# A change to a kernel

A Trainium2 kernel in raw Bass. Each change is traced through the code before it is run; then its result is given, and at the end why.

## The inputs

From the reference program:

~~~python
kernel_name = 'mk_decoder_postln_d1_seqx_r4_be45d5'
~~~

The reference program's inputs, by name, type and shape:

~~~text
x: float32 [16, 256, 256]
ctx_1024: float32 [16, 256, 256]
mask_BxS2_bk0: bool [16, 256]
L0_attn_W_in: float32 [2064, 256]
L0_attn_b_in: float32 [2064]
L0_attn_in_ln_w: float32 [256]
L0_attn_in_ln_b: float32 [256]
L0_attn_W_out: float32 [256, 512]
L0_attn_out_ln_w: float32 [256]
L0_attn_out_ln_b: float32 [256]
L0_attn_smear_factor: float32 [16]
L0_attn_log_scale: float32 [16]
L0_xattn_g1: float32 [256]
L0_xattn_b1: float32 [256]
L0_xattn_g2: float32 [256]
L0_xattn_b2: float32 [256]
L0_xattn_Wq: float32 [256, 1024]
L0_xattn_Wkv: float32 [256, 2048]
L0_xattn_Wout: float32 [1024, 256]
L0_ffn_Wr: float32 [256, 8]
L0_ffn_br: float32 [8]
L0_ffn_W1: float32 [8, 256, 1024]
L0_ffn_b1: float32 [8, 1024]
L0_ffn_W2: float32 [8, 1024, 256]
L0_ffn_b2: float32 [8, 256]
~~~

## The kernel

This version passes the check below. Parts that the changes do not touch are left out, as marked.

~~~python
from contextlib import ExitStack
import numpy as np
import concourse.bass as bass
from concourse import mybir
F32 = mybir.dt.float32
F32R = mybir.dt.float32r
U8 = mybir.dt.uint8
I32 = mybir.dt.int32
U32 = mybir.dt.uint32
ALU = mybir.AluOpType
ACT = mybir.ActivationFunctionType
AX_X = mybir.AxisListType.X
P = 128
B, S, D = 16, 256, 256
TC = S // P
KC = D // P
EPS = 1e-5
HEADS = 16
DH_A = 32
D_EXP = HEADS * DH_A
EC = D_EXP // P
HPC = P // DH_A
# ... lines 23 to 25 left out
INNER = HEADS * DH_X
XC = INNER // P
N_KEYS = 2 * S
NC = N_KEYS // P
PX_RING = 8
X_SCALE = 1.0 / float(np.sqrt(DH_X))
MASKED = -1.0e30
E, F, TOP = 8, 1024, 2
T = B * S
# ... lines 35 to 48 left out
class Signal:
    def __init__(self, sem, per, start=None):
        self.sem, self.per = sem, per
        self.start = per if start is None else start
    def at(self, b, n):
# ... lines 54 to 60 stand in the diff
    with stack:
        def sem(name):
            return stack.enter_context(nc.semaphore(name))
        def sig(name, per, start=None):
            return Signal(sem(name), per, start)
        def keep(name, shape, dt=F32):
            return stack.enter_context(nc.sbuf_tensor(name, shape, dt))
        passed = {e: sem(f"passed_{e}") for e in ("pool", "dve", "sp")}
        ident = keep("ident", [P, P])
        gates = keep("gates", [P, B + 1, TC, TOP])
        counts = keep("counts", [P, E])
        with ExitStack() as inner:
            def half(name, shape):
                return inner.enter_context(nc.sbuf_tensor(name, shape, F32))
            vx = half("x_vx", [P, NC, INNER])
            pt = half("x_pt", [P, PX_RING, N_KEYS])
            wkv_s = vx[:].rearrange("p (k h) n -> p k (h n)", k=KC)
            wq_s = pt[:, 0:KC * INNER // N_KEYS, :].rearrange("p (k h) n -> p k (h n)", k=KC)
            wox = half("wox", [P, XC, D])
            wr_s = half("wr_s", [P, KC, E])
            col = half("col", [P, 28])
# ... lines 82 to 96 stand in the diff
        def bank(name):
            return stack.enter_context(nc.psum_tensor(name, [P, 512], F32))
        win_s = wkv_s
        win_hi = sb("win_hi", [P, KC, 4 * D_EXP], F32R)
        win_lo = sb("win_lo", [P, KC, 4 * D_EXP], F32R)
# ... lines 102 to 106 left out
        onw, onb = row[:, 0:256], row[:, 256:512]
# ... lines 108 to 110 left out
        q_scale = sb("q_scale", [P, EC])
        q_bias = sb("q_bias", [P, EC])
# ... lines 113 to 118 left out
        x_raw = sb("x_raw", [P, TC, D])
        zx = sb("zx", [P, TC, D])
        xn_t = sb("xn_t", [P, KC, S])
        xn_hi = sb("xn_hi", [P, KC, S], F32R)
        xn_lo = sb("xn_lo", [P, KC, S], F32R)
# ... lines 124 to 131 left out
        q_hi = sb("q_hi", [P, EC, S], F32R)
        q_lo = sb("q_lo", [P, EC, S], F32R)
        k_hi = sb("k_hi", [P, EC, S], F32R)
        k_lo = sb("k_lo", [P, EC, S], F32R)
# ... lines 136 to 141 stand in the diff
        prob = sb("prob", [P, PROB_RING, 3 * P])
        low = sb("low", [P, HEADS, TC])
        den = sb("den", [P, HEADS, TC])
        rden = sb("rden", [P, EC, TC])
        rden_wide = sb("rden_wide", [P, TC, EC, DH_A])
        scaled_silu = sb("scaled_silu", [P, S])
# ... lines 148 to 156 stand in the diff
        mv = sb("mv", [P, len(LNS), TC, 2])
        var_eps = sb("var_eps", [P, len(LNS), TC])
        rstd = sb("rstd", [P, len(LNS), TC])
        proj = [bank(f"proj{i}") for i in range(2)]
        score = [bank(f"score{i}") for i in range(2)]
        ptb = [bank(f"ptb{i}") for i in range(2)]
        av = [bank(f"av{i}") for i in range(2)]
# ... lines 164 to 172 stand in the diff
            apart_ = [sig(f"{name}{n}", max(k for k, g in zip(NTH, (0, 1, 1)) if g == n)) for n in range(2)]
# ... lines 174 to 180 stand in the diff
        pos_steps, p_half_ready = sig("pos_steps", 4), sig("p_half_ready", 2)
        q_split, k_split = sig("q_split", 2), sig("k_split", 2)
        out_used = sig("out_used", 1)
        silu_ready = sig("silu_ready", 1, 0)
        score_filled, score_taken = sig("score_filled", HEADS), sig("score_taken", HEADS)
# ... lines 186 to 191 stand in the diff
        N_CONSTS, N_VCONSTS, N_IN, N_LATE = 10, 8 + KC, 16 * (9 + 2 * EC), 16 * 4
        xn_hi_ready, xn_split = sig("xn_hi_ready", 1), sig("xn_split", 1)
        def gate_columns(w, k):
# ... lines 195 to 200 stand in the diff
            def rows_of(nb):
                return x[nb].rearrange("(c p) d -> p c d", p=P)
            def pass_wait(s, value):
                sp.wait_ge(s.sem, value)
                sp.sem_inc(passed["sp"], 1)
            def spread_to(parts, g, sources):
# ... lines 207 to 230 stand in the diff
            w_in_rows = w_in_t.rearrange("(k p) n -> p k n", p=P)
            sp.dma_start(win_s, w_in_rows[:, :, 0:4 * D_EXP]).then_inc(in_weights, 16)
            sp.dma_start(win_y[:], w_in_rows[:, :, 4 * D_EXP:W_COLS]).then_inc(in_weights, 16)
            sp.dma_start(x_again[:], rows_of(0)).then_inc(again_loaded.sem, 16)
            sp.wait_ge(consts, N_CONSTS)
            sp.dma_start(list_dram[0:JUNK, :].rearrange("(p n) a -> p (n a)", p=P), no_token[:].rearrange("p n a -> p (n a)")).then_inc(list_zeroed, 16)
# ... lines 237 to 244 stand in the diff
            sp.dma_start(wr_s[:], wr.rearrange("(k p) n -> p k n", p=P)).then_inc(late_weights, 16)
# ... lines 246 to 259 stand in the diff
            sp.wait_ge(x_loaded.sem, x_loaded.at(B, 16))
            for g in range(HPC):
                sp.wait_ge(parts_loaded[g].sem, parts_loaded[g].at(B - 1, parts_loaded[g].per))
        @block.gpsimd
        def _(pool):
            pool.memset(ident[:], 0.0).then_inc(consts, 1)
# ... lines 266 to 281 left out
            def reciprocal_root(b, ln):
                pool.wait_ge(stats_ready[ln].sem, stats_ready[ln].at(b, NTH[ln]))
                pool.sem_inc(passed["pool"], 1)
                pool.tensor_scalar(var_eps[:, ln, :], mv[:, ln, :, 1], EPS, None, ALU.add).then_inc(var_ready[ln].sem, 1)
                pool.wait_ge(var_ready[ln].sem, var_ready[ln].at(b, NTH[ln]))
                pool.tensor_tensor(rstd[:, ln, :], var_eps[:, ln, :], minus_half[:], ALU.pow).then_inc(rstd_ready[ln].sem, 1)
            def low_q(b):
                for n in range(2):
                    m = slice(2 * n, 2 * n + 2)
                    f = QP + n
                    pool.wait_ge(proj_taken[f % 2].sem, proj_taken[f % 2].at(b, f // 2 + 1))
                    pool.tensor_tensor(q_lo[:, m, :], q_t[:, m, :], q_hi[:, m, :].bitcast(F32), ALU.subtract).then_inc(q_split.sem, 1)
            def low_k(b):
                for n in range(2):
                    m = slice(2 * n, 2 * n + 2)
                    pool.wait_ge(k_hi_ready.sem, k_hi_ready.at(b, n + 1))
# ... lines 298 to 324 stand in the diff
            for hh in range(HPC):
                act.dma_start(smls[DH_A * hh:DH_A * (hh + 1), :],
                              heads_rows[hh:hh + 1, 0:2 * EC].broadcast_to([DH_A, 2 * EC])).then_inc(in_weights, 16)
# ... lines 328 to 338 left out
            def taken(ins, f):
                ins.then_inc(proj_taken[f % 2].sem, 1)
            def filled(b, f):
                act.wait_ge(proj_filled.sem, proj_filled.at(b, f + 1))
            def exps(b, u):
# ... lines 344 to 349 left out
            def take_transposed(b, u):
                act.wait_ge(pt_filled.sem, pt_filled.at(b, u + 1))
                act.wait_ge(av_done.sem, av_done.at(b, u // EC - 1))
                nc.scalar.copy(pt[:, u % PT_RING, :], ptb[u % 2][:, 0:3 * P]).then_inc(pt_taken[u % 2].sem, 1)
            def take_xt(b):
                filled(b, XT)
                for k in range(KC):
                    ins = nc.scalar.activation(xn_t[:, k, :], proj[XT % 2][:, k * S:(k + 1) * S], ACT.Identity,
                                               bias=inb[:, k:k + 1], scale=inw[:, k:k + 1])
                taken(ins, XT)
                act.wait_ge(proj_taken[XT % 2].sem, proj_taken[XT % 2].at(b, XT // 2 + 1))
                nc.scalar.copy(xn_hi[:], xn_t[:]).then_inc(xn_hi_ready.sem, 1)
# ... lines 362 to 380 stand in the diff
                for i in range(2):
                    m = 2 * n + i
                    ins = nc.scalar.activation(k_prev[:, m, 1:S + 1], proj[f % 2][:, i * S:(i + 1) * S], ACT.Identity,
                                               bias=bk[:, m:m + 1], scale=smear[:, m:m + 1])
                ins.then_inc(k_prev_ready.sem, 1)
            def high_k(b, n):
                f = KP + n
                act.wait_ge(proj_taken[f % 2].sem, proj_taken[f % 2].at(b, f // 2 + 1))
                nc.scalar.copy(k_hi[:, 2 * n:2 * n + 2, :], k_t[:, 2 * n:2 * n + 2, :]).then_inc(k_hi_ready.sem, 1)
            def tanh_p(b, n):
                f = PP + n
                act.wait_ge(p_half_ready.sem, p_half_ready.at(b, n + 1))
                act.wait_ge(silu_ready.sem, silu_ready.at(b, 1))
                for i in range(2):
                    m = 2 * n + i
                    ins = nc.scalar.activation(p_tanh[:, m, :], proj[f % 2][:, i * S:(i + 1) * S], ACT.Tanh,
                                               bias=half_bp[:, m:m + 1], scale=0.5)
                taken(ins, f)
            def take_output(c):
                def part(b):
                    filled(b, WO + c)
                    act.wait_ge(out_used.sem, out_used.at(b - 1, 1))
                    taken(nc.scalar.copy(out_s[:, c, :], proj[(WO + c) % 2][:, 0:D]), WO + c)
                return part
            def projections(b):
# ... lines 406 to 432 stand in the diff
        def _(dve):
            def apart(signal, value):
                dve.wait_ge(signal.sem, value)
                dve.sem_inc(passed["dve"], 1)
            def filled(b, f):
                dve.wait_ge(proj_filled.sem, proj_filled.at(b, f + 1))
            def taken(ins, f):
# ... lines 440 to 445 stand in the diff
                ins = dve.tensor_copy(q_parts[3 * DH_A:P, g, :, :],
                                      own_rows[3 * DH_A:P, g, :].unsqueeze(2).broadcast_to([P - 3 * DH_A, EC, S]))
            ins.then_inc(consts_v, 1)
            dve.wait_ge(consts_a, 2)
            dve.wait_ge(in_weights, N_IN)
            dve.tensor_scalar(unsmear[:], smear[:], -0.5, 0.5, ALU.mult, ALU.add).then_inc(consts_v, 1)
# ... lines 452 to 459 left out
            dve.wait_ge(consts_v, 6)
            dve.tensor_scalar(smear[:], smear[:], 0.5, 0.5, ALU.mult, ALU.add)
            dve.tensor_tensor(q_bias[:], bq, q_scale[:], ALU.mult)
            dve.tensor_tensor(k_prev[:, :, 0], unsmear[:], bk, ALU.mult).then_inc(consts_v, 1)
            for k in range(KC):
                dve.wait_ge(consts_a, 2 + k + 1)
# ... lines 466 to 480 stand in the diff
                ins.then_inc(half_stats[ln].sem, 1)
                apart(half_stats[ln], half_stats[ln].at(b, NTH[ln]))
                for c in range(TC):
                    ins = dve.bn_aggr(mv[:, ln, c, :], stat[:, ln, c, :])
                ins.then_inc(stats_ready[ln].sem, 1)
            def normalise(ln, out, src, c):
                return dve.tensor_scalar(out, src, mv[:, ln, c, 0:1], rstd[:, ln, c:c + 1], ALU.subtract, ALU.mult)
# ... lines 488 to 506 stand in the diff
                dve.tensor_copy(pos_parts[0:HEADS, :], pos[:]).then_inc(pos_steps.sem, 1)
                dve.wait_ge(pos_steps.sem, pos_steps.at(b, 3))
                dve.tensor_tensor(pos_parts[32:32 + HEADS, :], pos[:], pos_parts[0:HEADS, :].bitcast(F32),
                                  ALU.subtract).then_inc(pos_steps.sem, 1)
            def take_k(b, n):
# ... lines 512 to 521 left out
            def half_p(b, n):
# ... lines 523 to 529 left out
            def gate(b, g):
                if g == 0:
                    filled(b, WO + 1)
                dve.wait_ge(gated.sem, gated.at(b, g))
                dve.wait_ge(av_done.sem, av_done.at(b, g + 1))
# ... lines 535 to 547 stand in the diff
                dve.wait_ge(proj_taken[f % 2].sem, proj_taken[f % 2].at(b - 1, f // 2 + 1))
                dve.scalar_tensor_tensor(out=silu_p, in0=p_tanh[:], scalar=1.0, in1=p_half[:],
                                         op0=ALU.add, op1=ALU.mult).then_inc(silu_ready.sem, 1)
            def masked_scores(b, u):
                apart(pt_filled, pt_filled.at(b, u - PROB_RING + 1))
# ... lines 553 to 558 left out
            def one_over_sums(b, g):
                dve.wait_ge(exp_ready.sem, exp_ready.at(b, EC * (g + 1)))
                dve.reciprocal(rden[:], den[:, EC * g:EC * (g + 1), :]).then_inc(rden_known.sem, 1)
            def widen(b, g):
                dve.wait_ge(rden_known.sem, rden_known.at(b, g + 1))
                dve.wait_ge(av_done.sem, av_done.at(b, g))
                dve.tensor_copy(rden_wide[:], rden[:].rearrange("p m c -> p c m").unsqueeze(3).broadcast_to([P, TC, EC, DH_A])).then_inc(rden_ready.sem, 1)
            def out_stats(b):
# ... lines 567 to 629 stand in the diff
                pe.wait_ge(proj_taken[f % 2].sem, proj_taken[f % 2].at(b, f // 2))
                return proj[f % 2]
            def in_sbuf(b, f):
                pe.wait_ge(proj_taken[f % 2].sem, proj_taken[f % 2].at(b, f // 2 + 1))
# ... lines 634 to 645 left out
            def x_transposed(b):
                bk_ = free(b, XT)
                pe.wait_ge(zx_ready.sem, zx_ready.at(b, 1))
                for k in range(KC):
                    for c in range(TC):
                        ins = transpose(bk_[:, k * S + c * P:k * S + (c + 1) * P], zx[:, c, k * P:(k + 1) * P], ident[:])
                full(ins)
            def project_y(b):
                bk_ = free(b, YP)
                in_sbuf(b, XT)
# ... lines 656 to 662 stand in the diff
                if i == 1:
                    full(ins)
            def chunks_of(f0, col0):
                return [lambda b, m=m: chunk(b, f0 + m // 2, m % 2, col0 + m * P) for m in range(EC)]
# ... lines 667 to 670 left out
            def scores(b, u):
# ... lines 672 to 678 left out
                ins.then_inc(score_filled.sem, 1)
            def transposes(b, u):
                pe.wait_ge(pt_taken[u % 2].sem, pt_taken[u % 2].at(b, u // 2))
                pe.wait_ge(exp_ready.sem, exp_ready.at(b, u + 1))
                for i in range(3):
                    ins = transpose(ptb[u % 2][:, i * P:(i + 1) * P], prob[:, u % PROB_RING, i * P:(i + 1) * P], ident[:])
# ... lines 685 to 692 stand in the diff
                    transpose(av[g % 2][:, S + c * P:S + (c + 1) * P], rden_wide[:, c, :, :].rearrange("p m d -> p (m d)"), ident[:])
                for k in range(2):
                    pe.wait_ge(pt_taken[k].sem, pt_taken[k].at(b, 2 * g + 2))
# ... lines 696 to 702 left out
            def output(c):
                def part(b):
                    pe.wait_ge(gated.sem, gated.at(b - 1, HPC))
                    bk_ = free(b, WO + c)
                    full(project(bk_[:, 0:D], lambda k: gated_t[:, k, c * P:(c + 1) * P], lambda k: wo[:, k, :], EC))
                return part
            for g in range(HPC):
                ins = matmul(av[g // 2][:, (g % 2) * S:(g % 2 + 1) * S], ident[:], causal[:], start=True, stop=True)
            ins.then_inc(av_done.sem, 1)
            for m in range(EC):
# ... lines 713 to 750 stand in the diff
                part(B)
def cross_phase(nc, sem, passed, sig, ctx_in, mask, x1_dram, x2_dram, list_dram, ident, vx, pt, wq_s, wkv_s, wox, wr_s, col, row,
                gates, counts):
    FILLS = 26
# ... lines 755 to 759 left out
    LNS = LN_LAT, LN_CTX, LN_X2 = range(3)
    UNITS = 2 * HEADS
    PROB_RING = 6
    QUADS = HEADS // 4
    with ExitStack() as stack:
        def sb(name, shape, dt=F32):
            return stack.enter_context(nc.sbuf_tensor("x_" + name, shape, dt))
        def bank(name):
            return stack.enter_context(nc.psum_tensor("x_" + name, [P, 512], F32))
        def signal(name, per, start=None):
# ... lines 770 to 772 left out
        before = sb("before", [P, P])
# ... lines 774 to 792 left out
        q_hi = sb("q_hi", [P, XC, S], F32R)
        q_lo = sb("q_lo", [P, XC, S], F32R)
        whole = sb("whole", [P, WHOLES, 2 * S])
        k_hi = sb("k_hi", [P, XC, N_KEYS], F32R)
        k_lo = sb("k_lo", [P, XC, N_KEYS], F32R)
        prob = sb("prob", [P, PROB_RING, N_KEYS])
        low = sb("low", [P, UNITS])
        den = sb("den", [P, UNITS])
# ... lines 801 to 806 left out
        mv = sb("mv", [P, len(LNS), TC, 2])
        var_eps = sb("var_eps", [P, len(LNS), TC])
        rstd = sb("rstd", [P, len(LNS), TC])
# ... lines 810 to 829 left out
        proj = [bank(f"proj{i}") for i in range(2)]
# ... lines 831 to 833 left out
        consts, consts_v = sem("x_consts"), sem("x_consts_v")
        x1_loaded, ctx_loaded, mask_loaded = signal("x1_loaded", 16), signal("ctx_loaded", 16), signal("mask_loaded", 16)
        again_loaded, x2_stored = signal("again_loaded", 16, 0), signal("x2_stored", 16)
        scattered, scatter_over = signal("scattered", 16 * TC * TOP, 0), signal("scatter_over", 1)
        mask_ready = signal("mask_ready", 1)
        residual_ready = signal("residual_ready", 1)
        NTH = (1, 2, 1)
# ... lines 841 to 843 left out
        half_stats, stats_ready, var_ready, rstd_ready = (
            norm_signals(name) for name in ("half_stats", "stats_ready", "var_ready", "rstd_ready"))
        zlat_ready, zctx_ready, x2_ready = signal("zlat_ready", 1), signal("zctx_ready", 1), signal("x2_ready", 1)
        proj_filled = signal("proj_filled", FILLS)
        proj_taken = [signal(f"proj_taken{i}", FILLS // 2) for i in range(2)]
# ... lines 849 to 851 left out
        score_filled, score_taken = signal("score_filled", UNITS), signal("score_taken", UNITS)
        exp_ready, prob_ready = signal("exp_ready", UNITS), signal("prob_ready", HEADS)
        rden_ready = signal("rden_ready", HEADS)
        pt_filled = signal("pt_filled", UNITS)
        pt_taken = [signal(f"pt_taken{i}", HEADS) for i in range(2)]
        av_done = signal("av_done", XC)
# ... lines 858 to 875 left out
            def pass_wait(s, value):
                sp.wait_ge(s.sem, value)
                sp.sem_inc(passed["sp"], 1)
# ... lines 879 to 994 left out
            def taken(ins, f):
                ins.then_inc(proj_taken[f % 2].sem, 1)
            def filled(b, f):
                act.wait_ge(proj_filled.sem, proj_filled.at(b, f + 1))
            def exps(b, u):
                act.wait_ge(score_taken.sem, score_taken.at(b, u + 1))
                slot = prob[:, u % PROB_RING, :]
                nc.scalar.activation(slot, slot, ACT.Exp, bias=low[:, u:u + 1], scale=-1.0,
                                     accum_out=den[:, u:u + 1]).then_inc(exp_ready.sem, 1)
            def take_transposed(b, u):
                act.wait_ge(pt_filled.sem, pt_filled.at(b, u + 1))
                act.wait_ge(av_done.sem, av_done.at(b, u // 4 - 1))
                nc.scalar.copy(pt[:, u % PX_RING, :], ptb[u % 2][:, :]).then_inc(pt_taken[u % 2].sem, 1)
# ... lines 1008 to 1037 left out
            def take_v(b, f, n, half):
                filled(b, f)
                last = (b, XC // 2) if half == 0 else (b - 1, XC)
                act.wait_ge(av_done.sem, av_done.at(*last))
                taken(nc.scalar.copy(vx[:, n, 512 * half:512 * (half + 1)], proj[f % 2][:, :]), f)
            def part(n):
                return lambda b: high_part(b, n)
# ... lines 1045 to 1083 left out
            def filled(b, f):
                dve.wait_ge(proj_filled.sem, proj_filled.at(b, f + 1))
            def taken(ins, f):
                ins.then_inc(proj_taken[f % 2].sem, 1)
# ... lines 1088 to 1107 left out
            def normalise(ln, out, src, c):
                return dve.tensor_scalar(out, src, mv[:, ln, c, 0:1], rstd[:, ln, c:c + 1], ALU.subtract, ALU.mult)
# ... lines 1110 to 1142 left out
            def take_v(b, f, n, half):
                filled(b, f)
                last = (b, XC // 2) if half == 0 else (b - 1, XC)
                dve.wait_ge(av_done.sem, av_done.at(*last))
                taken(dve.tensor_copy(vx[:, n, 512 * half:512 * (half + 1)], proj[f % 2][:, :]), f)
# ... lines 1148 to 1214 left out
            def part(n):
                return lambda b: take_part(b, n)
# ... lines 1217 to 1261 left out
            def in_sbuf(b, f):
                pe.wait_ge(proj_taken[f % 2].sem, proj_taken[f % 2].at(b, f // 2 + 1))
# ... lines 1264 to 1426 left out
        def sb(name, shape, dt=F32):
            return stack.enter_context(nc.sbuf_tensor(name, shape, dt))
        def bank(name):
            return stack.enter_context(nc.psum_tensor(name, [P, 512], F32))
        def sig(name, per, start=None):
            return Signal(sem(name), per, RING * per if start is None else start)
# ... lines 1433 to 1517 left out
            def pass_wait(s, value):
                if not (isinstance(value, int) and value <= 0):
                    sp.wait_ge(s.sem, value)
                    sp.sem_inc(passed["sp"], 1)
# ... lines 1522 to 1877 left out
    smear, scale = a("L0_attn_smear_factor"), a("L0_attn_log_scale")
# ... lines 1879 to 1909 left out
~~~

## The check

Each version is built for the chip and then run in the instruction-level simulator with its race detector on. The run must end, and the outputs must be finite and agree with the reference within bounds. A version can fail by a data race, a semaphore race, a deadlock, NaN or inf, wrong values, a read of memory that it has not written, or a refusal by the build. The simulator fills memory that was never written with NaN and refuses most reads of bytes that still belong to an earlier tile.

## Change 1, to the kernel above

~~~diff
--- before.py
+++ after.py
@@ -54,7 +54,7 @@
         return b * self.per + (self.start + n)
 def decoder_layer(nc, x, ctx_in, mask, w_in_t, w_out_t, wq, wkv, wout, cols, rows, heads_rows, y_bias, wr,
                   w1, b1, w2, b2, out):
-    x1_dram = nc.dram_tensor("x1_rows", (T + S, D), F32).ap()
+    x1_dram = nc.dram_tensor("x1_rows", (T + 2 * S, D), F32).ap()
     x2_dram = nc.dram_tensor("x2_rows", (T + S, D), F32).ap()
     list_dram = nc.dram_tensor("expert_list", (LIST, ENTRY), I32).ap()
     stack = ExitStack()
@@ -82,15 +82,16 @@
             row = half("row", [P, 2 * D + E])
             self_phase(nc, sem, passed, sig, x, w_in_t, w_out_t, wq, wkv, wout, wr, cols, rows, heads_rows, y_bias, x1_dram,
                        list_dram, ident, wq_s, wkv_s, wox, wr_s, col, row, pt[:, KC * INNER // N_KEYS:, :])
-            cross_phase(nc, sem, passed, sig, ctx_in, mask, x1_dram, x2_dram, list_dram, ident, vx, pt, wq_s, wkv_s, wox, wr_s, col,
+            cross_phase(nc, sem, passed, sig, ctx_in, mask, x1_dram[S:T + 2 * S, :], x2_dram, list_dram, ident, vx, pt, wq_s, wkv_s, wox, wr_s, col,
                         row, gates, counts)
         expert_phase(nc, sem, passed, w1, b1, w2, b2, x2_dram, list_dram, out, ident, gates, counts)
 def self_phase(nc, sem, passed, sig, x, w_in_t, w_out_t, wq, wkv, wout, wr, cols, rows, heads_rows, y_bias, x1_dram, list_dram,
                ident, wq_s, wkv_s, wox, wr_s, col, row, spare):
     FILLS = 12
-    XT, YP, QP, WO, KP, PP, VP = 0, 1, 2, 4, 6, 8, 10
+    XT, YP, KP, QP, WO, PP, VP = 0, 1, 2, 4, 6, 8, 10
     LNS = LN_X, LN_OUT, LN_RES = range(3)
-    PROB_RING, PT_RING = 6, 2 * EC
+    PROB_RING, PT_RING = 4, 2 * EC
+    LAG = 3
     with ExitStack() as stack:
         def sb(name, shape, dt=F32):
             return stack.enter_context(nc.sbuf_tensor(name, shape, dt))
@@ -136,6 +137,7 @@
         q_parts = sb("q_parts", [P, HPC, EC, S], F32R)
         k_parts = sb("k_parts", [P, HPC, EC, S], F32R)
         v_a = sb("v_a", [P, TC, D_EXP])
+        v_next = sb("v_next", [P, TC, D_EXP])
         p_tanh = sb("p_tanh", [P, EC, S])
         p_half = sb("p_half", [P, EC, S])
         silu_p, gated_t = (spare[:, 2 * n:2 * n + 2, :].rearrange("p (m h) (i s) -> p (m h i) s", h=2, i=2) for n in range(2))
@@ -148,9 +150,7 @@
         bv_row = sb("bv_row", [P, D_EXP])
         pt = sb("pt", [P, PT_RING, 3 * P])
         x_again = sb("x_again", [P, TC, D])
-        x_res = sb("x_res", [P, TC, D])
         out_s = sb("out_s", [P, TC, D])
-        centred = sb("centred", [P, TC, D])
         res1 = sb("res1", [P, TC, D])
         x1 = sb("x1", [P, TC, D])
         stat = sb("stat", [P, len(LNS), TC, 6])
@@ -164,9 +164,9 @@
         in_weights, late_weights = sem("in_weights"), sem("late_weights")
         consts, consts_v, consts_a = sem("consts"), sem("consts_v"), sem("consts_a")
         list_zeroed, bias_spread = sem("list_zeroed"), sem("bias_spread")
-        x_loaded, again_loaded = sig("x_loaded", 16), sig("again_loaded", 16, 0)
+        x_loaded, again_loaded = sig("x_loaded", 16), sig("again_loaded", 16)
         parts_loaded = [sig(f"parts_loaded{g}", 16 * 8) for g in range(HPC)]
-        x1_stored = sig("x1_stored", 16)
+        x1_stored = sig("x1_stored", 16, 32)
         residual_ready = sig("residual_ready", 1)
         NTH = (1, 1, 2)
         def norm_signals(name):
@@ -174,7 +174,7 @@
             return [apart_[g] for g in (0, 1, 1)]
         half_stats, stats_ready, var_ready, rstd_ready = (
             norm_signals(name) for name in ("half_stats", "stats_ready", "var_ready", "rstd_ready"))
-        zx_ready, x_res_ready, x1_ready = sig("zx_ready", 1), sig("x_res_ready", 1), sig("x1_ready", 1)
+        zx_ready, x_res_ready, x1_ready = sig("zx_ready", 1), sig("x_res_ready", 1), sig("x1_ready", 1, 2)
         proj_filled = sig("proj_filled", FILLS)
         proj_taken = [sig(f"proj_taken{i}", FILLS // 2) for i in range(2)]
         k_prev_ready, k_hi_ready = sig("k_prev_ready", 2), sig("k_hi_ready", 2)
@@ -186,6 +186,7 @@
         exp_ready, rden_ready = sig("exp_ready", HEADS), sig("rden_ready", HPC)
         rden_known = sig("rden_known", HPC)
         gate_scaled = sig("gate_scaled", HPC)
+        v_ready = sig("v_ready", TC)
         pt_filled = sig("pt_filled", HEADS)
         pt_taken = [sig(f"pt_taken{i}", HEADS // 2) for i in range(2)]
         av_done, gated = sig("av_done", HPC), sig("gated", HPC)
@@ -195,6 +196,8 @@
             return w[:, k, 3 * D_EXP:4 * D_EXP].rearrange("p (g m d) -> p g m d", g=HPC, m=EC)
         def gate_columns_of(w, k):
             return w[:, k, 3 * D_EXP:4 * D_EXP].rearrange("p (m g d) -> p g m d", g=HPC, m=EC)
+        def unit(b, n):
+            return (b, n) if n >= 0 else (b - 1, n + HEADS)
         block = stack.enter_context(nc.Block())
         @block.sync
         def _(sp):
@@ -207,24 +210,25 @@
                 for place, src in enumerate(sources):
                     sp.dma_start(parts[DH_A * place:DH_A * (place + 1), g, :, :].bitcast(F32),
                                  src[DH_A * g:DH_A * (g + 1), :, :].bitcast(F32)).then_inc(parts_loaded[g].sem, 16)
-            def spread_q_and_pos(b, g):
+            def spread(b, g):
+                if g == 0:
+                    sp.wait_ge(pos_steps.sem, pos_steps.at(b, 4))
                 sp.wait_ge(score_filled.sem, score_filled.at(b, EC * g + EC))
-                spread_to(q_parts, g, (q_hi, q_lo, q_hi))
                 for n in range(2):
                     sp.dma_start(k_parts[3 * DH_A + n * HEADS:3 * DH_A + (n + 1) * HEADS, g, :, :].bitcast(F32),
                                  pos_parts[32 * n:32 * n + HEADS, :].bitcast(F32).unsqueeze(1).broadcast_to([HEADS, EC, S])).then_inc(parts_loaded[g].sem, 16)
-            def spread_early(b):
-                sp.wait_ge(q_split.sem, q_split.at(b, 2))
-                sp.wait_ge(pos_steps.sem, pos_steps.at(b, 4))
-                for g in range(HPC - 1):
-                    spread_q_and_pos(b, g)
-                sp.wait_ge(k_split.sem, k_split.at(b, 2))
-                for g in range(HPC - 1):
-                    spread_to(k_parts, g, (k_hi, k_hi, k_lo))
-            def spread_last(b):
-                g = HPC - 1
-                spread_q_and_pos(b, g)
+                if g == 0:
+                    sp.wait_ge(k_split.sem, k_split.at(b, 2))
                 spread_to(k_parts, g, (k_hi, k_hi, k_lo))
+                if g == 0:
+                    sp.wait_ge(q_split.sem, q_split.at(b, 2))
+                spread_to(q_parts, g, (q_hi, q_lo, q_hi))
+            def store_x1(b):
+                pass_wait(x1_ready, x1_ready.at(b, 1))
+                sp.dma_start(x1_dram.rearrange("(b c p) d -> b p c d", c=TC, p=P)[b + 1], x1[:]).then_inc(x1_stored.sem, 16)
+            def load_again(b, batch):
+                pass_wait(residual_ready, residual_ready.at(b - 1, 1))
+                sp.dma_start(x_again[:], rows_of(batch)).then_inc(again_loaded.sem, 16)
             sp.dma_start(x_raw[:], rows_of(0)).then_inc(x_loaded.sem, 16)
             sp.dma_start(col[:], cols).then_inc(in_weights, 16)
             sp.dma_start(row[:], rows.broadcast_to([P, rows.shape[1]])).then_inc(in_weights, 16)
@@ -237,8 +241,8 @@
             sp.wait_ge(zx_ready.sem, zx_ready.at(-1, 1))
             sp.dma_start(x_raw[:], rows_of(1)).then_inc(x_loaded.sem, 16)
             sp.wait_ge(consts_v, N_VCONSTS)
-            spread_early(-1)
-            spread_last(-1)
+            for g in range(HPC):
+                spread(-1, g)
             sp.dma_start(wkv_s, wkv.rearrange("(k p) n -> p k n", p=P)).then_inc(late_weights, 16)
             sp.dma_start(wq_s, wq.rearrange("(k p) n -> p k n", p=P)).then_inc(late_weights, 16)
             sp.dma_start(wox[:], wout.rearrange("(m p) n -> p m n", p=P)).then_inc(late_weights, 16)
@@ -246,14 +250,14 @@
             with sp.Fori(0, B) as b:
                 pass_wait(zx_ready, zx_ready.at(b, 1))
                 sp.dma_start(x_raw[:], rows_of((b + 2) % B)).then_inc(x_loaded.sem, 16)
-                pass_wait(x_res_ready, x_res_ready.at(b, 1))
-                sp.dma_start(x_again[:], rows_of(b)).then_inc(again_loaded.sem, 16)
-                spread_early(b)
-                pass_wait(x1_ready, x1_ready.at(b, 1))
-                sp.dma_start(x1_dram.rearrange("(b c p) d -> b p c d", c=TC, p=P)[b], x1[:]).then_inc(x1_stored.sem, 16)
-                spread_last(b)
-            sp.wait_ge(x1_ready.sem, x1_ready.at(B, 1))
-            sp.dma_start(x1_dram.rearrange("(b c p) d -> b p c d", c=TC, p=P)[B], x1[:]).then_inc(x1_stored.sem, 16)
+                for g in range(HPC - 1):
+                    spread(b, g)
+                load_again(b, (b + B - 1) % B)
+                store_x1(b - 1)
+                spread(b, HPC - 1)
+            load_again(B, B - 1)
+            for b in (B - 1, B):
+                store_x1(b)
             sp.wait_ge(x1_stored.sem, x1_stored.at(B, 16))
             sp.wait_ge(list_zeroed, 16)
             sp.wait_ge(late_weights, N_LATE)
@@ -298,27 +302,50 @@
                     pool.tensor_tensor(k_lo[:, m, :], k_t[:, m, :], k_hi[:, m, :].bitcast(F32), ALU.subtract).then_inc(k_split.sem, 1)
             def residual(b):
                 pool.wait_ge(again_loaded.sem, again_loaded.at(b, 16))
-                pool.wait_ge(residual_ready.sem, residual_ready.at(b - 1, 1))
-                pool.tensor_tensor(x_res[:], x_again[:], onb.unsqueeze(1).broadcast_to([P, TC, D]), ALU.add).then_inc(x_res_ready.sem, 1)
-            pool.sem_inc(x_res_ready.sem, 1)
-            for s in (var_ready, rstd_ready):
-                for ln in (LN_OUT, LN_RES):
-                    pool.sem_inc(s[ln].sem, 1)
-            reciprocal_root(-1, LN_X)
+                pool.tensor_tensor(x_again[:], x_again[:], onb.unsqueeze(1).broadcast_to([P, TC, D]), ALU.add).then_inc(x_res_ready.sem, 1)
+            def low_x(b):
+                pool.wait_ge(xn_hi_ready.sem, xn_hi_ready.at(b, 1))
+                pool.tensor_tensor(xn_lo[:], xn_t[:], xn_hi[:].bitcast(F32), ALU.subtract).then_inc(xn_split.sem, 1)
+            def values_in_place(b):
+                pool.wait_ge(av_done.sem, av_done.at(b - 1, HPC))
+                for f in (VP, VP + 1):
+                    pool.wait_ge(proj_taken[f % 2].sem, proj_taken[f % 2].at(b - 1, f // 2 + 1))
+                    pool.sem_inc(passed["pool"], 1)
+                    pool.tensor_copy(v_a[:, f - VP, :], v_next[:, f - VP, :]).then_inc(v_ready.sem, 1)
+            def normalise(ln, out, src, ready, b):
+                pool.wait_ge(rstd_ready[ln].sem, rstd_ready[ln].at(b, NTH[ln]))
+                pool.sem_inc(passed["pool"], 1)
+                for c in range(TC):
+                    ins = pool.tensor_scalar(out[:, c, :], src[:, c, :], mv[:, ln, c, 0:1], rstd[:, ln, c:c + 1], ALU.subtract, ALU.mult)
+                ins.then_inc(ready.sem, 1)
+            def x_normalised(b):
+                reciprocal_root(b, LN_X)
+                normalise(LN_X, zx, x_raw, zx_ready, b)
+            def x1_of(b):
+                reciprocal_root(b, LN_RES)
+                pool.wait_ge(x1_stored.sem, x1_stored.at(b, 0))
+                normalise(LN_RES, x1, res1, x1_ready, b)
+            pool.sem_inc(x1_ready.sem, 1)
+            pool.sem_inc(v_ready.sem, TC)
+            x_normalised(-1)
             pool.wait_ge(in_weights, N_IN)
+            low_x(-1)
+            low_k(-1)
             low_q(-1)
-            low_k(-1)
-            reciprocal_root(0, LN_X)
+            x_normalised(0)
             with pool.Fori(0, B) as b:
+                low_x(b)
+                reciprocal_root(b - 1, LN_OUT)
+                values_in_place(b)
+                residual(b - 1)
+                low_k(b)
+                low_q(b)
+                x_normalised(b + 1)
+                x1_of(b - 1)
+            for b in (B - 1, B):
+                reciprocal_root(b, LN_OUT)
                 residual(b)
-                low_q(b)
-                for ln in (LN_OUT, LN_RES):
-                    reciprocal_root(b, ln)
-                low_k(b)
-                reciprocal_root(b + 1, LN_X)
-            residual(B)
-            for ln in (LN_OUT, LN_RES):
-                reciprocal_root(B, ln)
+                x1_of(b)
         @block.scalar
         def _(act):
             act.dma_start(by[:], y_bias).then_inc(in_weights, 16)
@@ -362,19 +389,19 @@
             def take_y(b):
                 filled(b, YP)
                 taken(nc.scalar.activation(gate_tanh[:], proj[YP % 2][0:HEADS, 0:S], ACT.Tanh, bias=half_by[:, 0:1], scale=0.5), YP)
-            def take_q(b, n):
+            def take_q(b, n, i):
                 f = QP + n
-                if n == 0:
+                if n == 0 and i == 0:
                     act.wait_ge(q_split.sem, q_split.at(b - 1, 2))
                     for g in range(HPC):
                         act.wait_ge(parts_loaded[g].sem, parts_loaded[g].at(b - 1, parts_loaded[g].per))
                 filled(b, f)
+                m = 2 * n + i
                 for dst in (q_t, q_hi):
-                    for i in range(2):
-                        m = 2 * n + i
-                        ins = nc.scalar.activation(dst[:, m, :], proj[f % 2][:, i * S:(i + 1) * S], ACT.Identity,
-                                                   bias=q_bias[:, m:m + 1], scale=q_scale[:, m:m + 1])
-                taken(ins, f)
+                    ins = nc.scalar.activation(dst[:, m, :], proj[f % 2][:, i * S:(i + 1) * S], ACT.Identity,
+                                               bias=q_bias[:, m:m + 1], scale=q_scale[:, m:m + 1])
+                if i == 1:
+                    taken(ins, f)
             def smear_k(b, n):
                 f = KP + n
                 filled(b, f)
@@ -406,27 +433,30 @@
                 take_xt(b)
                 take_y(b)
                 for n in range(2):
-                    take_q(b, n)
-                for n in range(2):
                     smear_k(b, n)
                     high_k(b, n)
                 for n in range(2):
+                    for i in range(2):
+                        take_q(b, n, i)
+                for n in range(2):
                     tanh_p(b, n)
-            for s in (exp_ready, *pt_taken):
-                act.sem_inc(s.sem, s.per)
+            act.sem_inc(exp_ready.sem, HEADS)
+            for s in pt_taken:
+                act.sem_inc(s.sem, (HEADS - LAG) // 2)
+            act.sem_inc(pt_taken[0].sem, 1)
             projections(-1)
-            steps = {1: [take_xt], 2: [take_y], 3: [lambda b: take_q(b, 0)], 4: [lambda b: take_q(b, 1)],
-                     5: [take_output(0)], 6: [take_output(1)], 7: [lambda b: smear_k(b, 0)], 9: [lambda b: smear_k(b, 1), lambda b: high_k(b, 0)],
-                     11: [lambda b: high_k(b, 1)], 12: [lambda b: tanh_p(b, 0)],
+            steps = {1: [take_xt], 3: [take_y], 4: [lambda b: smear_k(b, 0)], 5: [lambda b: smear_k(b, 1)], 6: [lambda b: high_k(b, 0)],
+                     7: [lambda b: high_k(b, 1), lambda b: take_q(b, 0, 0)], 8: [lambda b: take_q(b, 0, 1)], 9: [lambda b: take_q(b, 1, 0)],
+                     10: [lambda b: take_q(b, 1, 1), take_output(0)], 11: [take_output(1)], 13: [lambda b: tanh_p(b, 0)],
                      14: [lambda b: tanh_p(b, 1)]}
             with act.Fori(0, B) as b:
-                for i in range(HEADS + 3):
-                    if i < HEADS:
-                        exps(b, i)
-                    if i >= 3:
-                        take_transposed(b, i - 3)
+                for i in range(HEADS):
+                    exps(b, i)
+                    take_transposed(*unit(b, i - LAG))
                     for part in steps.get(i, ()):
                         part(b)
+            for i in range(LAG):
+                take_transposed(*unit(B, i - LAG))
             for c in range(TC):
                 take_output(c)(B)
         @block.vector
@@ -440,6 +470,9 @@
                 ins.then_inc(proj_taken[f % 2].sem, 1)
             dve.memset(silu_p, 0.0)
             dve.memset(gated_t, 0.0)
+            for part in (prob, pt, v_a, out_s):
+                dve.memset(part[:], 0.0)
+            dve.memset(den[:], 1.0)
             dve.memset(one_keep[:], 1.0).then_inc(consts_v, 1)
             dve.wait_ge(consts, N_CONSTS)
             for g in range(HPC):
@@ -466,15 +499,12 @@
                 dve.tensor_tensor(win_lo[:, k, 0:3 * D_EXP], win_s[:, k, 0:3 * D_EXP], win_hi[:, k, 0:3 * D_EXP].bitcast(F32), ALU.subtract)
                 dve.tensor_tensor(gate_columns(win_lo, k), gate_columns_of(win_s, k), gate_columns(win_hi, k).bitcast(F32),
                                   ALU.subtract).then_inc(consts_v, 1)
-            for s in (half_stats, stats_ready):
-                for ln in (LN_OUT, LN_RES):
-                    dve.sem_inc(s[ln].sem, 1)
-            for s in (residual_ready, x1_ready, x1_stored, out_used, score_taken):
+            for s in (residual_ready, x1_stored, score_taken):
                 dve.sem_inc(s.sem, s.per)
             for s in (rden_known, rden_ready):
-                dve.sem_inc(s.sem, HPC)
+                dve.sem_inc(s.sem, HPC - 1)
             for s in (gate_scaled, gated):
-                dve.sem_inc(s.sem, HPC - 1)
+                dve.sem_inc(s.sem, HPC - 2)
             def stats(b, ln, sources):
                 for c in range(TC):
                     ins = dve.bn_stats(stat[:, ln, c, :], sources[c])
@@ -488,19 +518,12 @@
             def x_stats(b):
                 dve.wait_ge(x_loaded.sem, x_loaded.at(b, 16))
                 stats(b, LN_X, [x_raw[:, c, :] for c in range(TC)])
-            def x_normalised(b):
-                dve.wait_ge(rstd_ready[LN_X].sem, rstd_ready[LN_X].at(b, NTH[LN_X]))
-                for c in range(TC):
-                    ins = normalise(LN_X, zx[:, c, :], x_raw[:, c, :], c)
-                ins.then_inc(zx_ready.sem, 1)
-            def low_x(b):
-                dve.wait_ge(xn_hi_ready.sem, xn_hi_ready.at(b, 1))
-                dve.tensor_tensor(xn_lo[:], xn_t[:], xn_hi[:].bitcast(F32), ALU.subtract).then_inc(xn_split.sem, 1)
             def forget_gates(b):
                 dve.wait_ge(proj_taken[YP % 2].sem, proj_taken[YP % 2].at(b, YP // 2 + 1))
                 dve.tensor_scalar(gate_sig[:], gate_tanh[:], 0.5, 0.5, ALU.mult, ALU.add).then_inc(pos_steps.sem, 1)
                 dve.wait_ge(pos_steps.sem, pos_steps.at(b, 1))
                 dve.tensor_tensor_scan(pos[:], one_keep[:], gate_sig[:], 0.0, ALU.mult, ALU.add).then_inc(pos_steps.sem, 1)
+            def place_pos(b):
                 dve.wait_ge(pos_steps.sem, pos_steps.at(b, 2))
                 for g in range(HPC):
                     dve.wait_ge(parts_loaded[g].sem, parts_loaded[g].at(b - 1, parts_loaded[g].per))
@@ -535,13 +558,11 @@
                 dve.tensor_tensor(scaled_silu[:], av[g % 2][:, S:2 * S], silu_p[:, g, :], ALU.mult).then_inc(gate_scaled.sem, 1)
                 dve.wait_ge(gate_scaled.sem, gate_scaled.at(b, g + 1))
                 dve.tensor_tensor(gated_t[:, g, :], av[g % 2][:, 0:S], scaled_silu[:], ALU.mult).then_inc(gated.sem, 1)
-            def last_gate(b):
-                gate(b - 1, HPC - 1)
-            def take_v(b):
-                dve.wait_ge(av_done.sem, av_done.at(b - 1, HPC))
-                for f in (VP, VP + 1):
-                    filled(b - 1, f)
-                    taken(dve.tensor_tensor(v_a[:, f - VP, :], proj[f % 2][:, :], bv_row[:], ALU.add), f)
+            def take_v(b, c):
+                f = VP + c
+                filled(b, f)
+                dve.wait_ge(v_ready.sem, v_ready.at(b, c + 1))
+                taken(dve.tensor_tensor(v_next[:, c, :], proj[f % 2][:, :], bv_row[:], ALU.add), f)
             def silu(b):
                 dve.wait_ge(gated.sem, gated.at(b - 1, HPC))
                 f = PP + 1
@@ -567,63 +588,65 @@
                 f = WO + 1
                 dve.wait_ge(proj_taken[f % 2].sem, proj_taken[f % 2].at(b, f // 2 + 1))
                 stats(b, LN_OUT, [out_s[:, c, :] for c in range(TC)])
-            def residual_sum(b):
+            def centred(b):
+                dve.wait_ge(x1_ready.sem, x1_ready.at(b - 1, 1))
                 dve.wait_ge(rstd_ready[LN_OUT].sem, rstd_ready[LN_OUT].at(b, NTH[LN_OUT]))
                 for c in range(TC):
-                    ins = dve.scalar_tensor_tensor(out=centred[:, c, :], in0=out_s[:, c, :],
+                    ins = dve.scalar_tensor_tensor(out=res1[:, c, :], in0=out_s[:, c, :],
                                                    scalar=mv[:, LN_OUT, c, 0:1], in1=onw,
                                                    op0=ALU.subtract, op1=ALU.mult)
                 ins.then_inc(out_used.sem, 1)
+            def residual_sum(b):
                 dve.wait_ge(x_res_ready.sem, x_res_ready.at(b, 1))
                 dve.wait_ge(out_used.sem, out_used.at(b, 1))
                 for c in range(TC):
-                    ins = dve.scalar_tensor_tensor(out=res1[:, c, :], in0=centred[:, c, :], scalar=rstd[:, LN_OUT, c:c + 1],
-                                                   in1=x_res[:, c, :], op0=ALU.mult, op1=ALU.add)
+                    ins = dve.scalar_tensor_tensor(out=res1[:, c, :], in0=res1[:, c, :], scalar=rstd[:, LN_OUT, c:c + 1],
+                                                   in1=x_again[:, c, :], op0=ALU.mult, op1=ALU.add)
                 ins.then_inc(residual_ready.sem, 1)
             def residual_stats(b):
                 dve.wait_ge(residual_ready.sem, residual_ready.at(b, 1))
                 stats(b, LN_RES, [res1[:, c, :] for c in range(TC)])
-            def x1_of(b):
-                dve.wait_ge(x1_stored.sem, x1_stored.at(b, 0))
-                dve.wait_ge(rstd_ready[LN_RES].sem, rstd_ready[LN_RES].at(b, NTH[LN_RES]))
-                for c in range(TC):
-                    ins = normalise(LN_RES, x1[:, c, :], res1[:, c, :], c)
-                ins.then_inc(x1_ready.sem, 1)
-            dve.wait_ge(bias_spread, EC)
-            dve.tensor_copy(bv_row[:], proj[0][:, :]).then_inc(consts_v, 1)
             x_stats(-1)
-            x_normalised(-1)
-            low_x(-1)
             forget_gates(-1)
+            place_pos(-1)
             for n in range(2):
                 take_k(-1, n)
             for n in range(2):
                 half_p(-1, n)
             x_stats(0)
-            x_normalised(0)
-            steps = {0: [take_v], 1: [last_gate], 2: [low_x, silu], 3: [forget_gates], 7: [out_stats], 8: [residual_sum, lambda b: take_k(b, 0)], 9: [residual_stats, lambda b: gate(b, 0)],
-                     10: [lambda b: take_k(b, 1)], 11: [lambda b: half_p(b, 0)], 12: [x1_of], 13: [lambda b: half_p(b, 1), lambda b: gate(b, 1)],
-                     14: [lambda b: x_stats(b + 1)], 16: [lambda b: x_normalised(b + 1)], 17: [lambda b: gate(b, 2)]}
+            steps = {0: [lambda b: one_over_sums(b - 1, 3), lambda b: take_v(b - 1, 0)],
+                     1: [lambda b: widen(b - 1, 3), lambda b: gate(b - 1, 2)],
+                     2: [lambda b: take_v(b - 1, 1)],
+                     3: [lambda b: out_stats(b - 1)],
+                     4: [lambda b: one_over_sums(b, 0), forget_gates],
+                     5: [lambda b: widen(b, 0), lambda b: gate(b - 1, 3)],
+                     6: [lambda b: take_k(b, 0), lambda b: centred(b - 1)],
+                     7: [lambda b: take_k(b, 1)],
+                     8: [lambda b: one_over_sums(b, 1), silu],
+                     9: [lambda b: widen(b, 1), place_pos],
+                     10: [lambda b: x_stats(b + 1)],
+                     11: [lambda b: residual_sum(b - 1)],
+                     12: [lambda b: one_over_sums(b, 2), lambda b: residual_stats(b - 1)],
+                     13: [lambda b: widen(b, 2), lambda b: half_p(b, 0)],
+                     14: [lambda b: half_p(b, 1), lambda b: gate(b, 0)],
+                     15: [lambda b: gate(b, 1)]}
             with dve.Fori(0, B) as b:
-                for i in range(HEADS + 2):
-                    if i < HEADS:
-                        masked_scores(b, i)
-                    if i >= EC and i % EC == 0:
-                        one_over_sums(b, i // EC - 1)
-                    if i >= EC and i % EC == 1:
-                        widen(b, i // EC - 1)
-                    for part in steps.get(i, ()):
+                for i in range(HEADS):
+                    masked_scores(b, i)
+                    for part in steps[i]:
                         part(b)
-            take_v(B)
-            last_gate(B)
-            for part in (out_stats, residual_sum, residual_stats, x1_of):
-                part(B)
+            for i in (0, 1, 2, 5):
+                for part in (steps[i] if i != 5 else steps[i][1:]):
+                    part(B)
+            for b in (B - 1, B):
+                for part in (out_stats, centred, residual_sum, residual_stats):
+                    part(b)
         @block.tensor
         def _(pe):
             pe.wait_ge(consts, N_CONSTS)
             pe.wait_ge(in_weights, N_IN)
-            for s, n in ((score_filled, HEADS), (pt_filled, HEADS),
-                         (av_done, HPC - 1)):
+            for s, n in ((score_filled, HEADS), (pt_filled, HEADS - LAG),
+                         (av_done, HPC - 2)):
                 pe.sem_inc(s.sem, n)
             matmul, transpose = nc.tensor.matmul, nc.tensor.transpose
             def free(b, f):
@@ -656,7 +679,7 @@
                 full(project(bk_[0:HEADS, 0:S], lambda k: win_y[:, k, :], lambda k: xn_t[:, k, :], KC))
             def chunk(b, f, i, col0):
                 bk_ = free(b, f) if i == 0 else proj[f % 2]
-                if f == QP and i == 0:
+                if f == KP and i == 0:
                     pe.wait_ge(xn_split.sem, xn_split.at(b, 1))
                 ins = project_parts(bk_[:, i * S:(i + 1) * S], lambda a, k: win_parts[a][:, k, col0:col0 + P],
                                     lambda a, k: xn_parts[a][:, k, :])
@@ -685,8 +708,7 @@
                 ins.then_inc(pt_filled.sem, 1)
             def values(b, g):
                 if g == 0:
-                    in_sbuf(b - 1, VP)
-                    in_sbuf(b - 1, VP + 1)
+                    pe.wait_ge(v_ready.sem, v_ready.at(b, TC))
                 pe.wait_ge(gated.sem, gated.at(b, g - 1))
                 pe.wait_ge(rden_ready.sem, rden_ready.at(b, g + 1))
                 for c in range(TC):
@@ -713,38 +735,44 @@
                 transpose(proj[0][:, m * P:(m + 1) * P], bv[:, m:m + 1].broadcast_to([P, P]), ident[:]).then_inc(bias_spread, 1)
             pe.wait_ge(consts_v, N_VCONSTS)
             outputs = [output(c) for c in range(TC)]
-            inputs = [x_transposed, project_y, *chunks_of(QP, 0), *chunks_of(KP, D_EXP), *chunks_of(PP, 3 * D_EXP),
+            inputs = [x_transposed, project_y, *chunks_of(KP, D_EXP), *chunks_of(QP, 0), *chunks_of(PP, 3 * D_EXP),
                       lambda b: project_v(b, 0), lambda b: project_v(b, 1)]
             def skip(b, f):
                 free(b, f)
                 in_sbuf(b, f - 1) if f > 0 else in_sbuf(b - 1, FILLS - 1)
                 pe.sem_inc(proj_taken[f % 2].sem, 1)
                 pe.sem_inc(proj_filled.sem, 1)
-            n_first = 2 + EC
+            n_first = 2 + 2 * EC
             for part in inputs[:n_first]:
                 part(-1)
             for c in range(TC):
                 skip(-1, WO + c)
             for part in inputs[n_first:]:
                 part(-1)
-            before_ = {2: inputs[1], 3: inputs[3], 4: inputs[5]}
-            before_.update({6 + n: part for n, part in enumerate(inputs[n_first:])})
-            after_ = {0: inputs[0], 2: inputs[2], 3: inputs[4], 4: outputs[0], 5: outputs[1]}
+            k_chunks, q_chunks, p_chunks = (inputs[2 + n * EC:2 + (n + 1) * EC] for n in range(3))
+            v_parts = inputs[2 + 3 * EC:]
+            before_ = {3: k_chunks[0], 4: k_chunks[1], 5: k_chunks[3], 6: q_chunks[1], 7: q_chunks[3], 10: outputs[1], 12: p_chunks[1],
+                       13: p_chunks[3]}
+            after_ = {0: inputs[0], 2: inputs[1], 4: k_chunks[2], 5: q_chunks[0], 6: q_chunks[2], 8: outputs[0], 11: p_chunks[0],
+                      12: p_chunks[2], 14: v_parts[0], 15: v_parts[1]}
+            def group_over(b, i):
+                g = (i - EC - LAG) // EC
+                if (i - EC - LAG) % EC == 0:
+                    values(*((b, g) if g >= 0 else (b - 1, g + HPC)))
             scores(0, 0)
             with pe.Fori(0, B) as b:
-                for i in range(HEADS + 4):
+                for i in range(HEADS):
                     if i in before_:
                         before_[i](b)
-                    if 3 <= i < HEADS + 3:
-                        transposes(b, i - 3)
-                    if i + 1 < HEADS:
-                        scores(b, i + 1)
-                    elif i == HEADS + 2:
-                        scores(b + 1, 0)
-                    if i >= EC + 3 and (i - EC - 3) % EC == 0:
-                        values(b, (i - EC - 3) // EC)
+                    transposes(*unit(b, i - LAG))
+                    scores(*((b, i + 1) if i + 1 < HEADS else (b + 1, 0)))
+                    group_over(b, i)
                     if i in after_:
                         after_[i](b)
+            for i in range(LAG + 1):
+                if i < LAG:
+                    transposes(*unit(B, i - LAG))
+                group_over(B, i)
             for f in range(WO):
                 skip(B, f)
             for part in outputs:
~~~

### Trace

1. The hunks in the diff's order.
   - `x1_dram` grows to T+2S rows, and `cross_phase` takes it from row S.
   - Fill order becomes K, Q, WO. `PROB_RING` goes to 4 and `LAG` = 3 is new.
   - `v_next` is added; `x_res` and `centred` are dropped.
   - Starts of `again_loaded`, `x1_stored` and `x1_ready` change, `v_ready` is new, and `unit` is a helper.
   - SP: `spread`, `store_x1`, `load_again`.
   - Pool: takes over `low_x`, the value copy and both normalisations; `residual` now works in place on `x_again`.
   - ACT: per-chunk `take_q`, new steps and initial counts.
   - DVE: memsets, initial counts, `take_v` into `v_next`, split `centred`/`residual_sum`, new steps and tail.
   - PE: initial counts, a new order, and a lag carried over the loop edge.

2. DRAM rows. Stores run for b = -1..16 at index b+1 = 0..17, and (T+2S)/S = 18 batches. The slice from S puts the store of b at index b, the same place as before. In bounds.

3. Does `x1_stored` (per 16, start 32) count right? DVE adds 16. `x1_of(-1)` waits for at(-1,0) = 16. The store of -1 gives 32, which is what `x1_of(0)` needs. At the end 16 + 18·16 = 304, and at(16,16) = 256+32+16 = 304. For `x1_ready` (start 2), the Pool's 1 meets `centred(-1)`'s at(-2,1) = 1, and `x1_of(-1)` brings 2 = at(-1,1). Both agree.

4. The lagged attention units, first trip. `pt_taken` starts at 13//2 = 6 each, with one more on bank 0: 7 and 6. Units 13, 14 and 15 of b = -1 take banks 1, 0, 1, giving 8 and 8. `values(-1,3)` at i=3 wants 8 and 8. `av_done` starts at 2, and the causal matmuls' increment makes 3. `take_transposed(-1,13)` wants 2, `gate(-1,2)` wants 3, `values(-1,3)` makes 4. `rden_known` and `rden_ready` start at 3, and steps 0 and 1 make 4. `gated` starts at 2; gates 2 and 3 make 4, which `silu(0)` wants at step 8. These counts close.

5. Values. `v_ready` starts at 2. `take_v(-1,0)` wants 1, and `take_v(-1,1)` wants 2. `values_in_place(0)` waits for `av_done` 4, then for the `proj_taken` of each V fill, so it reads a finished `v_next`. Its two increments give 4, which `values(0,0)` wants. `take_v(0,0)` waits for 3, after the copy of that half has read `v_next`. `prob`, `pt`, `v_a`, `out_s` and `den` are memset before their early readers, so no NaN from those.

6. Output normalisation counts. `out_stats(-1)`, `centred(-1)`, `residual(-1)`, `residual_sum(-1)` and `residual_stats(-1)` now all run in trip 0. Before, each of them first ran for b = 0, so an initial increment stood for -1. The diff removes that stand-in for `half_stats`, `stats_ready`, `var_ready`, `rstd_ready`, `x_res_ready` and `out_used`. With them gone, `out_used.at(-1,1)` = 1 is reached by `centred(-1)` alone, and `x_res_ready.at(-1,1)` = 1 by `residual(-1)` alone.

7. Is `residual_ready` treated the same way? It is still `sig("residual_ready", 1)`, so at(b,1) = b+2 and at(-1,1) = 1. The new list is `for s in (residual_ready, x1_stored, score_taken): dve.sem_inc(s.sem, s.per)`, so it starts at 1. `residual_sum(-1)` then increments it to 2, `residual_sum(0)` to 3, and in general `residual_sum(b)` leaves b+3. Every wait for at(b,1) = b+2 is already met by `residual_sum(b-1)`, or by the initial increment for b = -1. The signal is one early throughout.

8. Who relies on it? `load_again(b, ...)` does `pass_wait(residual_ready, residual_ready.at(b - 1, 1))` and then DMAs into `x_again`. For b = 0 the value is 1, met by the initial increment. The bytes are still wanted: `residual_sum(-1)`, in DVE step 11, has `in1=x_again[:, c, :]`. A middle trip, b = 7: the wait is at(6,1) = 8, which `residual_sum(5)` already gives, while `residual_sum(6)` is the reader in that trip.

9. Might another wait order the DMA behind that read? Before `load_again(b)`, SP passes `spread(b, 0..2)`, with `pos_steps`, `k_split`, `q_split` and `score_filled.at(b, 12)`.
   - `score_filled` 12 comes from `scores(b,11)`, issued by PE at i=10.
   - DVE's step 11 follows `masked_scores(b,11)`, which needs those same scores, so `residual_sum(b-1)` becomes ready about when SP is released.
   - `q_split` comes from Pool after `residual(b-1)`, so the in-place add is closed, yet nothing there waits for DVE's step 11.
   - `place_pos` is step 9, before it.
   
   No line orders the DVE read against the DMA write of the same `x_again` bytes.

10. Other users of the early signal. `residual_stats(b)` waits for at(b,1) = b+2, already met before `residual_sum(b)` issues. It reads `res1`, which `residual_sum` just wrote. The Trainium skill, on the Vector engine, states that the drain does not make a same-engine read-after-write safe without a semaphore. In the loop, with other DVE work between the two, and in the tail, where `for part in (out_stats, centred, residual_sum, residual_stats)` puts them side by side, the wait holds nothing. A second unordered pair, met later.

11. Does anything stop the run before trip 0's step 11? `take_output(0)` at ACT step 10 waits for `out_used.at(b-1,1)`, given by `centred(b-1)` at DVE step 6. `centred(-1)` waits for `rstd_ready` of LN_OUT at 1. Pool does that root after `low_x(0)`, whose `xn_hi_ready` comes from ACT step 1. `values_in_place(0)` needs `values(-1,3)` on PE at i=3, which needs only steps 0 and 1 of DVE. No cycle appears. For space, `x_res` and `centred` (2 KiB each) and two `prob` slots (3 KiB) go, and `v_next` (4 KiB) comes, so the total falls.

12. Forecast. The counts of the lagged pipeline close, with no deadlock or refusal in sight. The fault met first is the load into `x_again` in trip 0, released by the leftover initial increment of `residual_ready` while `residual_sum(-1)` has yet to read. The race detector should report it as a DMA write against a DVE read; the `res1` pair is a second of the same kind. The semaphore's own increments all come from DVE in order, so a data race is the likelier label.

Verdict before the run: it fails with a data race (chance of passing: 5 in 100).

### Result

The version deadlocked.

~~~text
DeadlockException: Deadlock detected!
simulate(): machine quiescent with 12 timeline(s) still parked — deadlock:
  The program has branches, so an instruction said to be still to come may never run.
  Core 0: PE is stuck at I-1208 (EventSemaphore, just before kernel.py:674): consts_v (Sem106) is 9 and must be >= 10. Everything found on this core that adds to it has run; DVE I-758 (TensorTensor, kernel.py:500) is the last in program order.
  Core 0: SP is stuck at I-64 (EventSemaphore, just before kernel.py:218): consts_v (Sem106) is 9 and must be >= 10. Everything found on this core that adds to it has run; DVE I-758 (TensorTensor, kernel.py:500) is the last in program order.
  Core 0: ACT is stuck at I-413 (EventSemaphore, just after kernel.py:364): consts_v (Sem106) is 9 and must be >= 10. Everything found on this core that adds to it has run; DVE I-758 (TensorTensor, kernel.py:500)
~~~

## Trying a fix

PE, SP and ACT all need consts_v (Sem106) at 10 and find 9; the message is cut in ACT's line. `N_VCONSTS` is 8 + KC = 10, but the change deleted `dve.wait_ge(bias_spread, EC)` and the `bv_row` copy with the tenth increment. `take_v` still reads `bv_row`, so the copy must return; lowering the count would leave it unwritten. Other slips: `residual_ready` keeps its initial increment (steps 7 to 10). PE's `before_[10]` waits for ACT's `take_q(b, 1, 1)`, which follows `take_transposed(b, 7)`, whose transpose PE issues only after `before_[10]`: `outputs[1]` belongs in `after_`. K now precedes Q, so `high_k` no longer follows `take_q`'s `parts_loaded` waits and may overwrite `k_hi` under `spread(b - 1, 3)`; a left-out line is unlikely to guard it.

~~~diff
--- before.py
+++ after.py
@@ -414,4 +414,7 @@
                 f = KP + n
                 act.wait_ge(proj_taken[f % 2].sem, proj_taken[f % 2].at(b, f // 2 + 1))
+                if n == 0:
+                    for g in range(HPC):
+                        act.wait_ge(parts_loaded[g].sem, parts_loaded[g].at(b - 1, parts_loaded[g].per))
                 nc.scalar.copy(k_hi[:, 2 * n:2 * n + 2, :], k_t[:, 2 * n:2 * n + 2, :]).then_inc(k_hi_ready.sem, 1)
             def tanh_p(b, n):
@@ -500,5 +503,5 @@
                 dve.tensor_tensor(gate_columns(win_lo, k), gate_columns_of(win_s, k), gate_columns(win_hi, k).bitcast(F32),
                                   ALU.subtract).then_inc(consts_v, 1)
-            for s in (residual_ready, x1_stored, score_taken):
+            for s in (x1_stored, score_taken):
                 dve.sem_inc(s.sem, s.per)
             for s in (rden_known, rden_ready):
@@ -607,4 +610,6 @@
                 dve.wait_ge(residual_ready.sem, residual_ready.at(b, 1))
                 stats(b, LN_RES, [res1[:, c, :] for c in range(TC)])
+            dve.wait_ge(bias_spread, EC)
+            dve.tensor_copy(bv_row[:], proj[0][:, :]).then_inc(consts_v, 1)
             x_stats(-1)
             forget_gates(-1)
@@ -752,7 +757,7 @@
             k_chunks, q_chunks, p_chunks = (inputs[2 + n * EC:2 + (n + 1) * EC] for n in range(3))
             v_parts = inputs[2 + 3 * EC:]
-            before_ = {3: k_chunks[0], 4: k_chunks[1], 5: k_chunks[3], 6: q_chunks[1], 7: q_chunks[3], 10: outputs[1], 12: p_chunks[1],
+            before_ = {3: k_chunks[0], 4: k_chunks[1], 5: k_chunks[3], 6: q_chunks[1], 7: q_chunks[3], 12: p_chunks[1],
                        13: p_chunks[3]}
-            after_ = {0: inputs[0], 2: inputs[1], 4: k_chunks[2], 5: q_chunks[0], 6: q_chunks[2], 8: outputs[0], 11: p_chunks[0],
+            after_ = {0: inputs[0], 2: inputs[1], 4: k_chunks[2], 5: q_chunks[0], 6: q_chunks[2], 8: outputs[0], 10: outputs[1], 11: p_chunks[0],
                       12: p_chunks[2], 14: v_parts[0], 15: v_parts[1]}
             def group_over(b, i):
~~~

The restored copy brings `consts_v` to 10 and writes `bv_row` before `take_v`. `residual_ready` then counts only real sums, so `load_again(0)` waits for `residual_sum(-1)`, which does not depend on that load. Moving `outputs[1]` lets the transposes of unit 7 precede it. The new ACT waits name loads that SP issues in the trip before, so they close no cycle. A further race hidden in the reordered pipeline, or in left-out lines, remains the main risk. Chance of passing: 66 in 100.

The patched version passed the check.

The run confirms that the patched version gets past `consts_v` and passes the check as a whole; it was not run on a chip. No run tested the `residual_ready`, `outputs[1]` and `k_hi` hunks alone, and the last rests on a guess that left-out lines hold no guard. The patch cures the fault. The `parts_loaded` waits in `take_q` now repeat those added to `high_k` and could go.

## Why change 1 failed

The rule comes from the code and the message: a wait for a count cannot be met when all the increments that the program runs add up to less than that. Before the change the deleted copy supplied the missing one from the same place, ahead of `x_stats(-1)`, and its wait on `bias_spread` ordered it behind PE's transposes into `proj[0]`. A chip would hang too, since the Trainium skill's page on debugging hangs lists unsatisfiable semaphore waits as a cause.

The trace in hindsight. The forecast was wrong. Step 1 reduced the vector hunk to memsets, initial counts, `take_v`, the `centred`/`residual_sum` split, steps and tail, and never listed the removed `bv_row` copy. No later step visited it. Step 5 traced the value path without asking who writes `bv_row`. Step 11 looked for a stop only inside trip 0, and step 12 concluded that there was no deadlock.

Step 11's "No cycle appears" is false for trip 0 as well: `outputs[1]` at i=10 waits in `free(b, WO + 1)` for fill 5, which ACT takes only behind transposes that PE has yet to issue. No run showed this stop alone, because the first deadlock came before the loop. The same step says that `values(-1, 3)` needs only steps 0 and 1 of DVE, and so leaves out its `pt_taken` waits, which need `take_transposed(-1, 15)` at ACT step 2, behind `exps(0, 2)`.

Steps 7 to 9 named another fault, which the deadlock also kept from being run: `residual_ready` is one early, so `load_again` is released while `x_again` is likely still to be read. The patched version drops that initial increment, and the weakened wait of `residual_stats` in step 10 goes with it. The trace also never weighed what the order of K before Q does to the `parts_loaded` waits, which stayed in `take_q`, behind `high_k`. The patched version repeats them in `high_k`.

To carry over. When a diff deletes or moves a block, list each semaphore increment and each write in it, then compare the remaining increments with the counts that any engine waits for.
